# A change to a kernel

A Trainium2 kernel in raw Bass. Each change is traced through the code before it is run; then its result is given, and at the end why.

## The inputs

From the reference program:

~~~python
kernel_name = 'mk_audio_tower_d1_tok_audfeat2048_r4_40c506'
~~~

The reference program's inputs, by name, type and shape:

~~~text
x: float32 [64, 4096, 1]
L0_tok_W: float32 [512, 128]
L0_tok_b: float32 [512]
L0_attn_Wq: float32 [3, 512, 512]
L0_attn_Wk: float32 [3, 512, 512]
L0_attn_Wv: float32 [3, 512, 512]
L0_attn_fc_w: float32 [512, 512]
L0_attn_fc_b: float32 [512]
L0_ffn_gate_w: float32 [512, 8]
L0_ffn_w1: float32 [8, 512, 448]
L0_ffn_w2: float32 [8, 448, 512]
L0_ffn_w3: float32 [8, 512, 448]
L0_ffn_sw1: float32 [512, 448]
L0_ffn_sw2: float32 [448, 512]
L0_ffn_sw3: float32 [512, 448]
L0_ffn_expert_bias: float32 [8]
~~~

## The kernel

This version passes the check below. Parts that the changes do not touch are left out, as marked.

~~~python
import concourse.bass as bass
from concourse import mybir
from contextlib import ExitStack
BATCH, SAMPLES = 64, 4096
PATCH, STRIDE = 128, 64
SEQ = (SAMPLES - PATCH) // STRIDE + 1
PAD_SEQ = 64
DIM, HEADS, HID, EXPERTS, TOPK = 512, 3, 448, 8, 2
P, LOG_P = 128, 7
TOKENS = BATCH * PAD_SEQ
TILES = TOKENS // P
KT = DIM // P
HB = HID // KT
SLOT_TILES = (TOKENS * TOPK + TOPK * (P - 1) + (EXPERTS - TOPK) * P) // P
assert SLOT_TILES % 2 == 1
EPS = 1e-5
A1 = PATCH + 1
BLK = 2 * HID + DIM
CHUNKS = EXPERTS * KT
assert CHUNKS == TILES
W_WORDS = KT * BLK
RING_PLACES = 3
GW = HID + EXPERTS
def audio_tower(nc, x, tokWT, tokW, tokb, WqT, WkT, WvT, fcT, fcb, wpack, swpack, ebias, out):
    f32, f32r, u32 = mybir.dt.float32, mybir.dt.float32r, mybir.dt.uint32
    ALU, ACT, AX = mybir.AluOpType, mybir.ActivationFunctionType, mybir.AxisListType
    ctx = ExitStack()
    with ctx:
        def sb(name, shape, dt=f32):
            return ctx.enter_context(nc.sbuf_tensor(name, shape, dt))
        def sem(name):
            return ctx.enter_context(nc.semaphore(name))
        xn_dram = nc.dram_tensor("xn_rows", [TOKENS + P, DIM], f32, kind="Internal").ap()
        parts_dram = nc.dram_tensor("expert_parts", [CHUNKS, P, 2 * BLK], f32, kind="Internal").ap()
        def words_of(tensor):
            place = [0]
            def words(n, *dims, parts=P):
                a = place[0]
                place[0] += n
                assert place[0] <= tensor.shape[1], (place[0], tensor.shape)
                v = tensor[0:parts, a:a + n]
                if len(dims) == 2:
                    v = v.rearrange("p (a b) -> p a b", a=dims[0])
                if len(dims) == 3:
                    v = v.rearrange("p (a b c) -> p a b c", a=dims[0], b=dims[1])
                return v
            return words
        def both(name, shape, dt, name2, shape2, dt2, skip=0):
            start = (nc.sbuf_base + 31) // 32 * 32
            return sb(name, shape, dt), nc.alloc_sbuf_tensor_at(name2, shape2, dt2, offset=start + 4 * skip)
        PLACE = 2 * W_WORDS
        SW_WORDS = KT * GW + KT * HID + KT * DIM
        RING = 2 * PLACE + 2 * SW_WORDS
        assert 2 * SW_WORDS >= PLACE
        at = (nc.sbuf_base + 31) // 32 * 32
        ring = sb("ring", [P, RING], f32r)
        fold = nc.alloc_sbuf_tensor_at("fold", [P, 2 * PLACE], f32, offset=at)
        shared = nc.alloc_sbuf_tensor_at("shared", [P, 2 * SW_WORDS], f32r, offset=at + 4 * 2 * PLACE)
# ... lines 59 to 64 left out
        FOLDED = 3 * HEADS * KT * A1 + KT * A1 + A1 + KT
# ... lines 66 to 69 left out
        A_T = words(KT * A1, KT, A1)
# ... lines 71 to 80 left out
        def shared_part(half):
            o = half * SW_WORDS
            return (shared[:, o:o + KT * GW].rearrange("p (k h) -> p k h", k=KT),
                    shared[:, o + KT * GW:o + KT * (GW + HID)].rearrange("p (k h) -> p k h", k=KT),
                    shared[0:HB, o + KT * (GW + HID):o + SW_WORDS].rearrange("p (k d) -> p k d", k=KT))
        sw1g_hl, sw3_hl, sw2_hl = zip(shared_part(0), shared_part(1))
        F_hl = sb("F_hl", [P, 2, HEADS, DIM], f32r)
        tokWT_hl = sb("tokWT_hl", [P, 2, DIM], f32r)
        TAIL = HEADS + 2
# ... lines 90 to 93 left out
        GT = words(HEADS * P, HEADS, P)
# ... lines 95 to 98 left out
        S = words(A1)
# ... lines 100 to 103 left out
        PT = words(P)
# ... lines 105 to 116 left out
        U = sb("U", [P, HEADS, P])
# ... lines 118 to 123 left out
        xn = sb("xn", [P, DIM])
        xnT_hl = sb("xnT_hl", [P, 2, KT, P], f32r)
        gate_t = sb("gate_t", [P, HID])
        act = sb("act", [P, HID])
        hT_hl = sb("hT_hl", [P, 2, KT, P], f32r)
        acc = sb("acc", [P, DIM])
        tail_raw = acc[0:TAIL, :]
        tokWT_raw = xn
        ident = sb("ident", [P, P])
# ... lines 133 to 141 left out
        score = [sb(f"score{c}", [P, 1]) for c in range(2)]
        xg = [xn, h2]
        xgT_hl, rgate, ract, rhT_hl, y_sb = xnT_hl, gate_t, act, hT_hl, acc
        words = words_of(scratch)
        TE = TILES * EXPERTS
        def te():
            return words(TE, TILES, EXPERTS)
        z, prob, choice, eq, oh1, oh2, M, incl, pos = (te() for _ in range(9))
        tmp = te()
        rmx, rsum, v1, i1, v2, i2 = (words(TILES) for _ in range(6))
        C = TOPK * TILES
# ... lines 153 to 156 left out
        CG = 4
        LB = 4
        G = C // (LB * CG)
# ... lines 160 to 164 left out
        bank = [ctx.enter_context(nc.psum_tensor(f"bank{i}", [P, DIM], f32)) for i in range(8)]
# ... lines 166 to 171 left out
        w_hi, w_lo, w_F = sem("w_hi"), sem("w_lo"), sem("w_F")
        s_expert = [sem(f"s_expert{b}") for b in range(2)]
# ... lines 174 to 186 left out
        T = {n: sem(n) for n in names}
# ... lines 188 to 190 left out
        R = {n: sem(n) for n in names}
# ... lines 192 to 194 left out
        def part(hl, half):
            return hl[:, half].bitcast(f32)
        def patch_rows(row, n):
            return bass.AP(tensor=x.tensor, offset=row * STRIDE, ap=[[STRIDE, n], [1, PATCH]])
        @block.sync
        def _(sp):
# ... lines 201 to 213 left out
            def patches_in(i):
                sp.wait_ge(T["t_pt"], i)
                sp.wait_ge(T["t_patch"], i)
                sp.dma_start(next_patches, bass.AP(tensor=x.tensor, offset=i * (P * STRIDE),
                                                   ap=[[STRIDE, P], [1, PATCH]])).then_inc(s_patch, 16)
            def store_xn(i):
                sp.wait_ge(T["t_xn"], i + 1)
                sp.dma_start(xn_t[bass.ds(i, 1)].rearrange("a p d -> (a p) d"), xn[:]).then_inc(s_xnst, 16)
            def store_acc(i):
                sp.wait_ge(T["t_acc"], i + 1)
                sp.dma_start(out_t[bass.ds(i, 1)].rearrange("a p d -> (a p) d"), acc[:]).then_inc(s_accst, 16)
            def block_in(i):
                sp.wait_ge(c_lo, i)
                sp.dma_start(blk_raw, wpack[bass.ds(i, 1)].rearrange("a p w -> (a p) w")).then_inc(s_raw, 16)
            def parts_out(i):
                sp.wait_ge(c_lo, i + 1)
                sp.dma_start(parts_dram[bass.ds(i, 1)].rearrange("a p w -> (a p) w"),
                             blk_hl[:].bitcast(f32).rearrange("p h w -> p (h w)")).then_inc(s_cut, 16)
            sp.dma_start(next_patches, patch_rows(0, P)).then_inc(s_patch, 16)
            sp.wait_ge(s_folded, 1)
            sp.wait_ge(w_lo, 3)
            sp.dma_start(blk_raw, wpack[0]).then_inc(s_raw, 16)
            patches_in(1)
            store_xn(0)
# ... lines 238 to 259 left out
            sp.wait_ge(s_cut, 16 * CHUNKS)
            def load_expert(e):
                for k in range(KT):
                    o = (e % RING_PLACES) * PLACE + k * 2 * BLK
                    if e > 0 or k >= 2:
                        sp.wait_ge(s_expert[k % 2], 16 * ((e * KT + k) // 2))
                    sp.dma_start(ring[:, o:o + 2 * BLK].bitcast(f32), parts_dram[e * KT + k]).then_inc(
                        s_expert[k % 2], 16)
            load_expert(0)
            load_expert(1)
            sp.wait_ge(r_done, 1)
# ... lines 271 to 273 left out
            for e in range(RING_PLACES, EXPERTS):
                sp.wait_ge(R["e_yps"], sp.value_load(first_tile[0:1, e - 2:e - 1], min_val=1,
                                                     max_val=SLOT_TILES + 1))
                load_expert(e)
        @block.gpsimd
        def _(pool):
            n = [0]
            def link(ins):
                n[0] += 1
                ins.then_inc(s_pc, 1)
                pool.wait_ge(s_pc, n[0])
            nc.gpsimd.memset(ones[:], 1.0 / DIM).then_inc(s_ones, 1)
            link(nc.gpsimd.memset(ident[:], 0.0))
            link(nc.gpsimd.affine_select(out=ident[:], in_=ident[:], compare_op=ALU.not_equal, fill=1.0,
# ... lines 288 to 296 left out
            link(nc.gpsimd.memset(y0[0:TAIL, :].bitcast(f32), 1.0))
            link(nc.gpsimd.memset(y0[32:32 + TAIL, :].bitcast(f32), 1.0))
            link(nc.gpsimd.memset(tail[:].bitcast(f32), 0.0))
            link(nc.gpsimd.memset(hT_hl[:].bitcast(f32), 0.0))
            link(nc.gpsimd.memset(mask[:], 1.0))
            for spare in (PAD_SEQ - 1, P - 1):
                link(nc.gpsimd.affine_select(out=mask[:], in_=mask[:], compare_op=ALU.not_equal, fill=0.0,
# ... lines 304 to 325 left out
            def token_tile(i, attend, ffn, more=True):
                a, f = i + 1, i
                if attend:
                    pool.wait_ge(T["t_vare"], a + 1)
                    nc.gpsimd.tensor_tensor(rstd[:], varsum[:], neg_half[:], ALU.pow).then_inc(T["t_rstd"], 1)
                if not ffn:
                    routing_constants()
                if ffn:
                    pool.wait_ge(c_hi, f + 1)
                    nc.gpsimd.tensor_tensor(blk_hl[:, 1, :], blk_raw, part(blk_hl, 0), ALU.subtract).then_inc(c_lo, 1)
                if more:
                    pool.wait_ge(T["t_yps"], a + 1)
                    pool.wait_ge(s_patch, 16 * (a + 2))
                    pool.sem_inc(s_issue, 1)
                    nc.gpsimd.tensor_copy(patches[:, 0:PATCH], next_patches).then_inc(T["t_patch"], 1)
                if attend:
                    pool.wait_ge(T["t_var2"], a + 1)
                    nc.gpsimd.tensor_tensor(rstd2[:], var2[:], neg_half[:], ALU.pow).then_inc(T["t_rstd2"], 1)
# ... lines 344 to 352 left out
            def hival_rows(g, b):
                pool.wait_ge(r_oh, LB * g + b + 1)
                for m, v in enumerate((valf, probf)):
                    ins = nc.gpsimd.tensor_tensor(
                        hival[b][:, :, m * SLOT_TILES:(m + 1) * SLOT_TILES], hihot[b][:],
                        v[:, bass.ds((LB * g + b) * CG, CG)].unsqueeze(2).broadcast_to([P, CG, SLOT_TILES]), ALU.mult)
                ins.then_inc(r_hival, 1)
# ... lines 360 to 368 left out
            def gather(t, c, first=False):
                j = 2 * t + c
                if not first:
                    pool.wait_ge(R["e_xps"], j - 1)
                nc.gpsimd.tensor_copy(g_idx[c][:], slot_idx[:, bass.ds(j, 1)]).then_inc(R["e_gidx"], 1)
                pool.wait_ge(R["e_gidx"], j + 1)
                pool.sem_inc(s_issue, 1)
                pool.indirect_dma_start(out=xg[c][:], out_offset=None, in_=xn_dram[:, :],
                                        in_offset=bass.IndirectOffsetOnAxis(ap=g_idx[c][:, 0:1], axis=0)
                                        ).then_inc(s_gather[c], 16)
            def scores(t, c, first=False):
                j = 2 * t + c
                if not first:
                    pool.wait_ge(R["e_act"], j - 1)
                nc.gpsimd.tensor_copy(score[c][:], slot_score[:, bass.ds(j, 1)]).then_inc(R["e_idx"], 1)
            def scatter(j, first=False):
                if not first:
                    pool.wait_ge(s_scatter, 16 * j)
                nc.gpsimd.tensor_copy(s_idx[:], slot_idx[:, bass.ds(j, 1)]).then_inc(R["e_sidx"], 1)
                pool.wait_ge(R["e_sidx"], j + 1)
                pool.wait_ge(R["e_ysb"], j + 1)
                pool.sem_inc(s_issue, 1)
                pool.indirect_dma_start(out=out[:, :], out_offset=bass.IndirectOffsetOnAxis(ap=s_idx[:, 0:1], axis=0),
                                        in_=y_sb[:], in_offset=None, compute_op=ALU.add).then_inc(s_scatter, 16)
# ... lines 393 to 415 left out
        def _(act_e):
            A = nc.scalar.activation
# ... lines 418 to 437 left out
            def patches_out(a):
                act_e.wait_ge(T["t_pt"], a + 1)
                A(PT[:], bank[0][:, 0:P], ACT.Copy)
                A(PT_hl[:, 0, :], bank[0][:, 0:P], ACT.Copy).then_inc(T["t_ptsb"], 1)
            def token_tile(i, attend, ffn, more=True, looped=False):
                a, f = i + 1, i
                if ffn:
                    act_e.wait_ge(T["t_xtps"], f + 1)
                    A(xnT_hl[:, 0], bank[7][:].rearrange("p (k t) -> p k t", k=KT), ACT.Copy).then_inc(T["t_xtsb"], 1)
                if attend:
                    act_e.wait_ge(T["t_ups"], a + 1)
                    for h in range(HEADS):
                        ins = A(U[:, h, :], bank[1][:, h * P:(h + 1) * P], ACT.Identity, bias=g_col[:, h:h + 1])
                    ins.then_inc(T["t_usb"], 1)
                if ffn:
                    act_e.wait_ge(T["t_xn"], f + 1)
                    act_e.wait_ge(T["t_acc"], f)
                    if not looped:
                        act_e.wait_ge(s_zrow, 32)
                    A(h2[:], bank[4][:], ACT.Copy).then_inc(T["t_h2sb"], 1)
                    act_e.wait_ge(s_raw, 16 * (f + 1))
                    act_e.wait_ge(s_cut, 16 * f)
                    A(blk_hl[:, 0, :], blk_raw, ACT.Copy).then_inc(c_hi, 1)
                    act_e.wait_ge(T["t_h1ps"], f + 1)
                    A(gate_t[:], bank[5][:, 0:HID], ACT.Tanh, scale=0.5).then_inc(T["t_tanh"], 1)
                if attend:
                    act_e.wait_ge(T["t_nmx"], a + 1)
                    for h in range(HEADS):
                        ins = A(ex[:, h, :], s2[:, h, :], ACT.Exp, bias=nmx[:, h:h + 1], scale=rscale[:, 0:1],
                                accum_out=esum[:, h:h + 1])
                    ins.then_inc(T["t_exp"], 1)
                    act_e.wait_ge(T["t_yps"], a + 1)
                    A(YT_hl[:, 0], bank[3][:, 0:HEADS * P].rearrange("p (h t) -> p h t", h=HEADS),
                      ACT.Copy).then_inc(T["t_ysb"], 1)
                    act_e.wait_ge(T["t_y0ps"], a + 1)
                    for q in (0, 32):
                        ins = A(y0[q:q + HEADS, :], bank[1][0:HEADS, HEADS * P:(HEADS + 1) * P], ACT.Copy)
                    ins.then_inc(T["t_y0"], 1)
                if ffn:
                    act_e.wait_ge(T["t_htps"], f + 1)
                    A(hT_hl[0:HB, 0], bank[2][0:HB, :].rearrange("p (k t) -> p k t", k=KT), ACT.Copy).then_inc(T["t_htsb"], 1)
                if attend:
                    if more:
                        patches_out(a + 1)
# ... lines 482 to 491 left out
            def x_out(j):
                act_e.wait_ge(R["e_xps"], j + 1)
                act_e.wait_ge(R["e_h3ps"], j)
                act_e.wait_ge(R["e_xlo"], j)
                A(xgT_hl[:, 0], bank[0][:].rearrange("p (k t) -> p k t", k=KT), ACT.Copy).then_inc(R["e_xsb"], 1)
            def silu(t, c):
                j = 2 * t + c
                act_e.wait_ge(R["e_h1ps"], j + 1)
                act_e.wait_ge(R["e_idx"], j + 1)
                act_e.wait_ge(R["e_act"], j)
                A(rgate[:], bank[1][:, 0:HID], ACT.Silu, scale=score[c][:, 0:1]).then_inc(R["e_gate"], 1)
            def h_out(j):
                act_e.wait_ge(R["e_htps"], j + 1)
                act_e.wait_ge(R["e_hlo"], j)
                A(rhT_hl[0:HB, 0], bank[3][0:HB, :].rearrange("p (k t) -> p k t", k=KT), ACT.Copy).then_inc(R["e_htsb"], 1)
            x_out(0)
            silu(0, 0)
            x_out(1)
# ... lines 510 to 521 left out
        def _(dve):
            V = nc.vector
            n = [0]
            def link(ins):
                n[0] += 1
                ins.then_inc(s_dv, 1)
                dve.wait_ge(s_dv, n[0])
# ... lines 529 to 531 left out
            link(V.tensor_tensor(A_T[:], A_T[:], A_mean[:].unsqueeze(1).broadcast_to([P, KT, A1]), ALU.subtract))
            V.tensor_tensor(bc2[:].unsqueeze(2), A_T[:, :, PATCH:A1], A_T[:, :, PATCH:A1], ALU.mult).then_inc(s_cen, 1)
            dve.wait_ge(s_sps, 1)
            V.tensor_scalar(S[:], bank[1][:, 0:A1], 1.0 / DIM, None, ALU.mult)
# ... lines 536 to 539 left out
            link(V.tensor_copy(shared[:, 0:SW_WORDS], sw_raw))
            V.tensor_tensor(shared[:, SW_WORDS:], sw_raw, shared[:, 0:SW_WORDS].bitcast(f32),
                            ALU.subtract).then_inc(w_lo, 1)
            for h in range(HEADS):
                dve.wait_ge(s_gfe, h + 1)
                V.scalar_tensor_tensor(out=F_hl[:, 1, h, :], in0=bank[4 * (h % 2) + 2][:], scalar=1.0 / HEADS,
                                       in1=part(F_hl, 0)[:, h, :], op0=ALU.mult, op1=ALU.subtract).then_inc(w_F, 1)
            dve.wait_ge(w_hi, 1)
            V.tensor_tensor(tokWT_hl[:, 1, :], tokWT_raw[:], part(tokWT_hl, 0), ALU.subtract).then_inc(w_lo, 1)
            dve.wait_ge(w_hi, 2)
            V.tensor_tensor(tail[32:32 + TAIL, :], tail_raw, tail[0:TAIL, :].bitcast(f32), ALU.subtract).then_inc(w_lo, 1)
            dve.wait_ge(w_lo, 3)
            def token_tile(i, attend, ffn):
                a, f = i + 1, i
                def step(name, at, ins):
                    ins.then_inc(T[name], 1)
                    dve.wait_ge(T[name], at + 1)
                if attend:
# ... lines 558 to 565 left out
                    dve.wait_ge(T["t_rstd"], a + 1)
                    V.tensor_scalar(diag[:], ident[:], rstd[:, 0:1], None, ALU.mult).then_inc(T["t_diag"], 1)
                    V.tensor_scalar(rscale[:], rstd[:], float(DIM) ** -0.5, None, ALU.mult)
                    V.tensor_tensor(rmask[:], rstd[:], mask[:], ALU.mult).then_inc(T["t_rm"], 1)
# ... lines 570 to 573 left out
                if attend:
# ... lines 575 to 587 left out
                    dve.wait_ge(T["t_rm"], a + 1)
                    V.tensor_scalar(nmx[:], mx[:], rscale[:, 0:1], -1.0, ALU.mult, ALU.mult).then_inc(T["t_nmx"], 1)
                if ffn:
                    dve.wait_ge(T["t_tanh"], f + 1)
                    V.scalar_tensor_tensor(out=act[:], in0=gate_t[:], scalar=1.0, in1=bank[5][:, 0:HID],
                                           op0=ALU.add, op1=ALU.mult).then_inc(T["t_sact"], 1)
                    V.tensor_copy(logits[:, bass.ds(f, 1), :].rearrange("p a e -> p (a e)"),
                                  bank[5][:, HID:GW]).then_inc(T["t_lg"], 1)
                if attend:
                    dve.wait_ge(T["t_exp"], a + 1)
# ... lines 598 to 604 left out
                if ffn:
                    dve.wait_ge(T["t_sact"], f + 1)
                    dve.wait_ge(T["t_h3ps"], f + 1)
                    V.scalar_tensor_tensor(out=act[:], in0=bank[6][:, 0:HID], scalar=0.5, in1=act[:],
                                           op0=ALU.mult, op1=ALU.mult).then_inc(T["t_act"], 1)
                if attend:
                    dve.wait_ge(T["t_ysb"], a + 1)
# ... lines 612 to 614 left out
                    V.tensor_tensor(y0[64:64 + HEADS, :], bank[1][0:HEADS, HEADS * P:(HEADS + 1) * P],
                                    y0[0:HEADS, :].bitcast(f32), ALU.subtract).then_inc(T["t_ylo"], 1)
                if ffn:
                    dve.wait_ge(T["t_htsb"], f + 1)
                    V.tensor_tensor(hT_hl[0:HB, 1], bank[2][0:HB, :].rearrange("p (k t) -> p k t", k=KT),
                                    hT_hl[0:HB, 0].bitcast(f32), ALU.subtract).then_inc(T["t_hlo"], 1)
                if attend:
                    dve.wait_ge(T["t_h2ps"], a + 1)
                    V.bn_stats(stats[:], bank[4][:]).then_inc(T["t_stats"], 1)
# ... lines 624 to 630 left out
                    V.tensor_scalar(xn[:], bank[4][:], aggr[:, 0:1], rstd2[:, 0:1], ALU.subtract,
                                    ALU.mult).then_inc(T["t_xn"], 1)
                if ffn:
                    dve.wait_ge(T["t_ops"], f + 1)
                    dve.wait_ge(T["t_h2sb"], f + 1)
                    dve.wait_ge(s_accst, 16 * f)
# ... lines 637 to 643 left out
            def bc(col):
                return col.unsqueeze(2).broadcast_to([P, TILES, EXPERTS])
# ... lines 646 to 655 left out
            def best(v, i, oh, k):
                link(V.reduce_max(v[:], choice[:], axis=AX.X))
                link(V.tensor_tensor(eq[:], choice[:], bc(v[:]), ALU.is_ge))
                link(V.scalar_tensor_tensor(out=eq[:], in0=eq[:], scalar=-float(EXPERTS), in1=iota_e[:],
                                            op0=ALU.mult, op1=ALU.add))
                link(V.tensor_reduce(i[:], eq[:], axis=AX.X, op=ALU.min))
                link(V.tensor_scalar(i[:], i[:], float(EXPERTS), None, ALU.add))
                link(V.tensor_tensor(oh[:], iota_e[:], bc(i[:]), ALU.is_equal))
                link(V.tensor_tensor(tmp[:], oh[:], prob[:], ALU.mult))
                link(V.reduce_sum(prob_k[:, k, :], tmp[:], axis=AX.X))
# ... lines 666 to 710 left out
            def onehot_rows(g, b):
                cols = bass.ds((LB * g + b) * CG, CG)
                V.tensor_tensor(hihot[b][:], iota_s[:].unsqueeze(1).broadcast_to([P, CG, SLOT_TILES]),
                                hif[:, cols].unsqueeze(2).broadcast_to([P, CG, SLOT_TILES]),
                                ALU.is_equal)
                V.tensor_tensor(lowhot[b][:], iota_p[:].unsqueeze(1).broadcast_to([P, CG, P]),
                                lowf[:, cols].unsqueeze(2).broadcast_to([P, CG, P]), ALU.is_equal).then_inc(r_oh, 1)
            for b in range(LB):
                onehot_rows(0, b)
# ... lines 720 to 726 left out
            def gate(t, c):
                j = 2 * t + c
                dve.wait_ge(R["e_gate"], j + 1)
                dve.wait_ge(R["e_h3ps"], j + 1)
                dve.wait_ge(R["e_htps"], j)
                V.scalar_tensor_tensor(out=ract[:], in0=bank[2][:, 0:HID], scalar=score[c][:, 0:1], in1=rgate[:],
                                       op0=ALU.mult, op1=ALU.mult).then_inc(R["e_act"], 1)
            def y_out(j):
                dve.wait_ge(R["e_yps"], j + 2)
                dve.wait_ge(s_scatter, 16 * j)
                V.tensor_copy(y_sb[:], bank[4][:]).then_inc(R["e_ysb"], 1)
            def x_lo(j):
                dve.wait_ge(R["e_xsb"], j + 1)
                V.tensor_tensor(xgT_hl[:, 1], bank[0][:].rearrange("p (k t) -> p k t", k=KT), part(xgT_hl, 0),
                                ALU.subtract).then_inc(R["e_xlo"], 1)
            def h_lo(j):
                dve.wait_ge(R["e_htsb"], j + 1)
                V.tensor_tensor(rhT_hl[0:HB, 1], bank[3][0:HB, :].rearrange("p (k t) -> p k t", k=KT),
                                rhT_hl[0:HB, 0].bitcast(f32), ALU.subtract).then_inc(R["e_hlo"], 1)
            x_lo(0)
            gate(0, 0)
            x_lo(1)
# ... lines 749 to 764 left out
        def _(pe):
            MM = nc.tensor.matmul
# ... lines 767 to 790 left out
            for h in range(HEADS):
                QA, KA, VA = qkvA[:, h], qkvA[:, HEADS + h], qkvA[:, 2 * HEADS + h]
# ... lines 793 to 806 left out
            pe.wait_ge(s_const, 1)
            MM(bank[7][:, 0:HEADS], ones_row[0:1, :], g00[0:1, :], start=True, stop=True).then_inc(s_f128, 1)
            pe.wait_ge(w_F, HEADS)
            pe.wait_ge(w_lo, 3)
            def products(dst, pairs, lo_ready, start=True, stop=True, halfway=lambda: None):
                for n, (x, w) in enumerate(pairs):
                    if n == 2:
                        halfway()
                    MM(dst, x[0], w[0], start=start and n == 0, stop=False)
                    MM(dst, x[0], w[1], start=False, stop=False)
                lo_ready()
                for n, (x, w) in enumerate(pairs):
                    ins = MM(dst, x[1], w[0], start=False, stop=stop and n == len(pairs) - 1)
                return ins
            def transpose_patches(a):
                pe.wait_ge(s_patch, 16 * a + 16)
                pe.wait_ge(T["t_rbc"], a)
                nc.tensor.transpose(bank[0][:, 0:P], next_patches, ident[:]).then_inc(T["t_pt"], 1)
            def y0_product(a, h):
                ins = MM(bank[1][0:HEADS, HEADS * P:(HEADS + 1) * P], onehot_h[:, h, :], mixw[:, h, :],
                         start=h == 0, stop=h == HEADS - 1)
                if h == HEADS - 1:
                    ins.then_inc(T["t_y0ps"], 1)
            def token_tile(i, attend, ffn, more=True):
                a, f = i + 1, i
                if attend:
                    pe.wait_ge(T["t_ptsb"], a + 1)
                    MM(bank[0][:, P:P + A1], PT[:], S[:], start=True, stop=True).then_inc(T["t_sps"], 1)
                    MM(bank[0][:, 384:384 + HEADS], PT[:], g_row[:], start=True, stop=True).then_inc(T["t_cps"], 1)
                if ffn:
                    pe.wait_ge(T["t_xn"], f + 1)
# ... lines 838 to 882 left out
                if ffn:
                    pe.wait_ge(T["t_act"], f + 1)
                    if attend:
                        pe.wait_ge(T["t_s1"], a + 1)
                    for k in range(KT):
                        ins = nc.tensor.transpose(bank[2][0:HB, k * P:(k + 1) * P], act[:, k * HB:(k + 1) * HB], ident[:])
                    ins.then_inc(T["t_htps"], 1)
                    for h in range(HEADS if attend else 0):
                        y0_product(a, h)
                if attend:
                    pe.wait_ge(T["t_ysb"], a + 1)
                    products(bank[4][:], [([YT_hl[:, n, h, :] for n in range(2)], [F_hl[:, n, h, :] for n in range(2)])
                                          for h in range(HEADS)],
                             lambda: pe.wait_ge(T["t_ylo"], a + 1), start=False, stop=False)
                    MM(bank[4][:], y0[:], tail[:], start=False, stop=True).then_inc(T["t_h2ps"], 1)
                    if more:
                        transpose_patches(a + 1)
                if ffn:
                    pe.wait_ge(T["t_htsb"], f + 1)
                    pe.wait_ge(T["t_lg"], f + 1)
                    products(bank[5][:], [([hT_hl[0:HB, n, k, :] for n in range(2)], [w[:, k, :] for w in sw2_hl])
                                          for k in range(KT)],
                             lambda: pe.wait_ge(T["t_hlo"], f + 1)).then_inc(T["t_ops"], 1)
            transpose_patches(0)
            token_tile(-1, True, False)
            token_tile(0, True, True)
# ... lines 909 to 914 left out
            MM(bank[0][:, 0:TE], tri[:], Mf, start=True, stop=True)
            MM(bank[1][:, 0:TE], ones[:], Mf, start=True, stop=True).then_inc(r_rank, 1)
            def list_group(g, b, first, last):
                pe.wait_ge(r_hival, LB * g + b + 1)
                for c in range(CG):
                    ins = MM(bank[2][:, 0:2 * SLOT_TILES], lowhot[b][:, c, :], hival[b][:, c, :],
                             start=first and c == 0, stop=last and c == CG - 1)
                ins.then_inc(r_ohused, 1)
                return ins
# ... lines 924 to 928 left out
            for b in range(LB):
                list_group(G - 1, b, False, b == LB - 1)
            nc.tensor.transpose(bank[3][:, 0:P], ident[:], ident[:]).then_inc(r_list, 1)
            pe.wait_ge(r_done, 1)
            def transpose_rows(t, c):
                j = 2 * t + c
                pe.wait_ge(s_gather[c], 16 * t + 16)
                pe.wait_ge(R["e_xlo"], j)
                for k in range(KT):
                    ins = nc.tensor.transpose(bank[0][:, k * P:(k + 1) * P], xg[c][:, k * P:(k + 1) * P], ident[:])
                ins.then_inc(R["e_xps"], 1)
            def weights(place, k, offset, n, parts=P):
                o = place * PLACE + k * 2 * BLK + offset
                return [ring[0:parts, bass.ds(o + m * BLK, n)] for m in range(2)]
            def up(j, place, offset, dst, done):
                products(dst[:, 0:HID], [([xgT_hl[:, n, k, :] for n in range(2)], weights(place, k, offset, HID))
                                         for k in range(KT)],
                         lambda: pe.wait_ge(R["e_xlo"], j + 1)).then_inc(done, 1)
            def transpose_hidden(j):
                pe.wait_ge(R["e_act"], j + 1)
                pe.wait_ge(R["e_hlo"], j)
                for k in range(KT):
                    ins = nc.tensor.transpose(bank[3][0:HB, k * P:(k + 1) * P], ract[:, k * HB:(k + 1) * HB], ident[:])
                ins.then_inc(R["e_htps"], 1)
            def down(j, place):
                pe.wait_ge(R["e_htsb"], j + 1)
                pe.wait_ge(R["e_ysb"], j)
                products(bank[4][:], [([rhT_hl[0:HB, n, k, :] for n in range(2)], weights(place, k, 2 * HID, DIM, parts=HB))
                                      for k in range(KT)],
                         lambda: pe.wait_ge(R["e_hlo"], j + 1)).then_inc(R["e_yps"], 1)
            def place_of(j):
                return pe.value_load(tile_place[0:1, bass.ds(j, 1)], min_val=0, max_val=RING_PLACES - 1)
            def slot_tile(t, c, before=True, after=True):
                j = 2 * t + c
                e = pe.value_load(tile_expert[0:1, bass.ds(j, 1)], min_val=0, max_val=EXPERTS - 1)
                place = place_of(j)
                for b in range(2):
                    pe.wait_ge(s_expert[b], 16 * (KT // 2) * (e + 1))
                pe.wait_ge(R["e_xsb"], j + 1)
                if before:
                    pe.wait_ge(R["e_act"], j)
                up(j, place, 0, bank[1], R["e_h1ps"])
                if before:
                    transpose_hidden(j - 1)
                up(j, place, HID, bank[2], R["e_h3ps"])
                if after:
                    transpose_rows(t + c, 1 - c)
                if before:
                    down(j - 1, place_of(j - 1))
            nc.tensor.transpose(bank[4][:, 0:P], ident[:], ident[:]).then_inc(R["e_yps"], 1)
            transpose_rows(0, 0)
            slot_tile(0, 0, before=False)
# ... lines 981 to 987 left out
def kernel(x, L0_tok_W, L0_tok_b, L0_attn_Wq, L0_attn_Wk, L0_attn_Wv, L0_attn_fc_w, L0_attn_fc_b, L0_ffn_gate_w,
# ... lines 989 to 991 left out
    from concourse.bass_utils import run_bass_kernel_spmd
    def t(a):
        return np.ascontiguousarray(np.swapaxes(np.asarray(a), -1, -2))
    w1, w2, w3 = (np.asarray(w) for w in (L0_ffn_w1, L0_ffn_w2, L0_ffn_w3))
    wpack = np.zeros((EXPERTS, KT, P, BLK), w1.dtype)
    wpack[..., 0:HID] = w1.reshape(EXPERTS, KT, P, HID)
    wpack[..., HID:2 * HID] = w3.reshape(EXPERTS, KT, P, HID)
    wpack[:, :, 0:HB, 2 * HID:] = w2.reshape(EXPERTS, KT, HB, DIM)
    wpack = wpack.reshape(CHUNKS, P, BLK)
    swpack = np.zeros((P, KT * (GW + HID + DIM)), w1.dtype)
    up = swpack[:, 0:KT * GW].reshape(P, KT, GW)
    up[..., 0:HID] = np.asarray(L0_ffn_sw1).reshape(KT, P, HID).transpose(1, 0, 2)
    up[..., HID:] = np.asarray(L0_ffn_gate_w).reshape(KT, P, EXPERTS).transpose(1, 0, 2)
    swpack[:, 0:KT * GW] = up.reshape(P, KT * GW)
    swpack[:, KT * GW:KT * (GW + HID)] = np.asarray(L0_ffn_sw3).reshape(KT, P, HID).transpose(1, 0, 2).reshape(P, KT * HID)
    swpack[0:HB, KT * (GW + HID):] = np.asarray(L0_ffn_sw2).reshape(KT, HB, DIM).transpose(1, 0, 2).reshape(HB, KT * DIM)
    arrays = {
        "x": np.ascontiguousarray(np.asarray(x).reshape(-1)),
        "tokWT": t(L0_tok_W), "tokW": np.asarray(L0_tok_W), "tokb": np.asarray(L0_tok_b),
# ... lines 1011 to 1016 left out
    args = [nc.dram_tensor(f"in_{n}", a.shape, mybir.dt.from_np(a.dtype), kind="ExternalInput").ap()
            for n, a in arrays.items()]
    out = nc.dram_tensor("rows_out", (TOKENS + P, DIM), mybir.dt.float32, kind="ExternalOutput").ap()
# ... lines 1020 to 1024 left out
~~~

## The check

Each version is built for the chip and then run in the instruction-level simulator with its race detector on. The run must end, and the outputs must be finite and agree with the reference within bounds. A version can fail by a data race, a semaphore race, a deadlock, NaN or inf, wrong values, a read of memory that it has not written, or a refusal by the build. The simulator fills memory that was never written with NaN and refuses most reads of bytes that still belong to an earlier tile.

## Change 1, to the kernel above

~~~diff
--- before.py
+++ after.py
@@ -10,7 +10,9 @@
 TOKENS = BATCH * PAD_SEQ
 TILES = TOKENS // P
 KT = DIM // P
-HB = HID // KT
+FULL = HID // P
+REST = HID - FULL * P
+assert REST * 2 == P and FULL + 1 == KT
 SLOT_TILES = (TOKENS * TOPK + TOPK * (P - 1) + (EXPERTS - TOPK) * P) // P
 assert SLOT_TILES % 2 == 1
 EPS = 1e-5
@@ -20,6 +22,7 @@
 assert CHUNKS == TILES
 W_WORDS = KT * BLK
 RING_PLACES = 3
+EXPERT_DMAS = (2, 5)
 GW = HID + EXPERTS
 def audio_tower(nc, x, tokWT, tokW, tokb, WqT, WkT, WvT, fcT, fcb, wpack, swpack, ebias, out):
     f32, f32r, u32 = mybir.dt.float32, mybir.dt.float32r, mybir.dt.uint32
@@ -82,7 +85,7 @@
             o = half * SW_WORDS
             return (shared[:, o:o + KT * GW].rearrange("p (k h) -> p k h", k=KT),
                     shared[:, o + KT * GW:o + KT * (GW + HID)].rearrange("p (k h) -> p k h", k=KT),
-                    shared[0:HB, o + KT * (GW + HID):o + SW_WORDS].rearrange("p (k d) -> p k d", k=KT))
+                    shared[:, o + KT * (GW + HID):o + SW_WORDS].rearrange("p (k d) -> p k d", k=KT))
         sw1g_hl, sw3_hl, sw2_hl = zip(shared_part(0), shared_part(1))
         F_hl = sb("F_hl", [P, 2, HEADS, DIM], f32r)
         tokWT_hl = sb("tokWT_hl", [P, 2, DIM], f32r)
@@ -231,7 +234,7 @@
                              blk_hl[:].bitcast(f32).rearrange("p h w -> p (h w)")).then_inc(s_cut, 16)
             sp.dma_start(next_patches, patch_rows(0, P)).then_inc(s_patch, 16)
             sp.wait_ge(s_folded, 1)
-            sp.wait_ge(w_lo, 3)
+            sp.wait_ge(w_lo, 4)
             sp.dma_start(blk_raw, wpack[0]).then_inc(s_raw, 16)
             patches_in(1)
             store_xn(0)
@@ -260,11 +263,22 @@
             sp.wait_ge(s_cut, 16 * CHUNKS)
             def load_expert(e):
                 for k in range(KT):
+                    b = k % 2
+                    before = 16 * EXPERT_DMAS[b] * e + (16 if k >= 2 else 0)
+                    if before > 0:
+                        sp.wait_ge(s_expert[b], before)
                     o = (e % RING_PLACES) * PLACE + k * 2 * BLK
-                    if e > 0 or k >= 2:
-                        sp.wait_ge(s_expert[k % 2], 16 * ((e * KT + k) // 2))
-                    sp.dma_start(ring[:, o:o + 2 * BLK].bitcast(f32), parts_dram[e * KT + k]).then_inc(
-                        s_expert[k % 2], 16)
+                    src = parts_dram[e * KT + k]
+                    def part_in(p0, p1, to, a, n):
+                        sp.dma_start(ring[p0:p1, o + to:o + to + n].bitcast(f32), src[p0:p1, a:a + n]).then_inc(
+                            s_expert[b], 16)
+                    if k < FULL:
+                        part_in(0, P, 0, 0, 2 * BLK)
+                    else:
+                        part_in(0, REST, 0, 0, 2 * BLK)
+                        part_in(REST, P, 0, 0, 2 * HID)
+                        part_in(REST, P, 2 * HID, BLK + 2 * HID, DIM)
+                        part_in(REST, P, BLK, BLK, 2 * HID)
             load_expert(0)
             load_expert(1)
             sp.wait_ge(r_done, 1)
@@ -297,7 +311,6 @@
             link(nc.gpsimd.memset(y0[0:TAIL, :].bitcast(f32), 1.0))
             link(nc.gpsimd.memset(y0[32:32 + TAIL, :].bitcast(f32), 1.0))
             link(nc.gpsimd.memset(tail[:].bitcast(f32), 0.0))
-            link(nc.gpsimd.memset(hT_hl[:].bitcast(f32), 0.0))
             link(nc.gpsimd.memset(mask[:], 1.0))
             for spare in (PAD_SEQ - 1, P - 1):
                 link(nc.gpsimd.affine_select(out=mask[:], in_=mask[:], compare_op=ALU.not_equal, fill=0.0,
@@ -475,7 +488,7 @@
                     ins.then_inc(T["t_y0"], 1)
                 if ffn:
                     act_e.wait_ge(T["t_htps"], f + 1)
-                    A(hT_hl[0:HB, 0], bank[2][0:HB, :].rearrange("p (k t) -> p k t", k=KT), ACT.Copy).then_inc(T["t_htsb"], 1)
+                    A(hT_hl[:, 0], bank[2][:].rearrange("p (k t) -> p k t", k=KT), ACT.Copy).then_inc(T["t_htsb"], 1)
                 if attend:
                     if more:
                         patches_out(a + 1)
@@ -503,7 +516,7 @@
             def h_out(j):
                 act_e.wait_ge(R["e_htps"], j + 1)
                 act_e.wait_ge(R["e_hlo"], j)
-                A(rhT_hl[0:HB, 0], bank[3][0:HB, :].rearrange("p (k t) -> p k t", k=KT), ACT.Copy).then_inc(R["e_htsb"], 1)
+                A(rhT_hl[:, 0], bank[3][:].rearrange("p (k t) -> p k t", k=KT), ACT.Copy).then_inc(R["e_htsb"], 1)
             x_out(0)
             silu(0, 0)
             x_out(1)
@@ -540,6 +553,8 @@
             link(V.tensor_copy(shared[:, 0:SW_WORDS], sw_raw))
             V.tensor_tensor(shared[:, SW_WORDS:], sw_raw, shared[:, 0:SW_WORDS].bitcast(f32),
                             ALU.subtract).then_inc(w_lo, 1)
+            dve.wait_ge(w_lo, 1)
+            V.tensor_copy(sw2_hl[0][REST:P, FULL, :], sw2_hl[1][REST:P, FULL, :].bitcast(f32)).then_inc(w_lo, 1)
             for h in range(HEADS):
                 dve.wait_ge(s_gfe, h + 1)
                 V.scalar_tensor_tensor(out=F_hl[:, 1, h, :], in0=bank[4 * (h % 2) + 2][:], scalar=1.0 / HEADS,
@@ -548,7 +563,7 @@
             V.tensor_tensor(tokWT_hl[:, 1, :], tokWT_raw[:], part(tokWT_hl, 0), ALU.subtract).then_inc(w_lo, 1)
             dve.wait_ge(w_hi, 2)
             V.tensor_tensor(tail[32:32 + TAIL, :], tail_raw, tail[0:TAIL, :].bitcast(f32), ALU.subtract).then_inc(w_lo, 1)
-            dve.wait_ge(w_lo, 3)
+            dve.wait_ge(w_lo, 4)
             def token_tile(i, attend, ffn):
                 a, f = i + 1, i
                 def step(name, at, ins):
@@ -616,8 +631,8 @@
                                     y0[0:HEADS, :].bitcast(f32), ALU.subtract).then_inc(T["t_ylo"], 1)
                 if ffn:
                     dve.wait_ge(T["t_htsb"], f + 1)
-                    V.tensor_tensor(hT_hl[0:HB, 1], bank[2][0:HB, :].rearrange("p (k t) -> p k t", k=KT),
-                                    hT_hl[0:HB, 0].bitcast(f32), ALU.subtract).then_inc(T["t_hlo"], 1)
+                    V.tensor_tensor(hT_hl[:, 1], bank[2][:].rearrange("p (k t) -> p k t", k=KT),
+                                    part(hT_hl, 0), ALU.subtract).then_inc(T["t_hlo"], 1)
                 if attend:
                     dve.wait_ge(T["t_h2ps"], a + 1)
                     V.bn_stats(stats[:], bank[4][:]).then_inc(T["t_stats"], 1)
@@ -741,8 +756,8 @@
                                 ALU.subtract).then_inc(R["e_xlo"], 1)
             def h_lo(j):
                 dve.wait_ge(R["e_htsb"], j + 1)
-                V.tensor_tensor(rhT_hl[0:HB, 1], bank[3][0:HB, :].rearrange("p (k t) -> p k t", k=KT),
-                                rhT_hl[0:HB, 0].bitcast(f32), ALU.subtract).then_inc(R["e_hlo"], 1)
+                V.tensor_tensor(rhT_hl[:, 1], bank[3][:].rearrange("p (k t) -> p k t", k=KT),
+                                part(rhT_hl, 0), ALU.subtract).then_inc(R["e_hlo"], 1)
             x_lo(0)
             gate(0, 0)
             x_lo(1)
@@ -807,7 +822,7 @@
             pe.wait_ge(s_const, 1)
             MM(bank[7][:, 0:HEADS], ones_row[0:1, :], g00[0:1, :], start=True, stop=True).then_inc(s_f128, 1)
             pe.wait_ge(w_F, HEADS)
-            pe.wait_ge(w_lo, 3)
+            pe.wait_ge(w_lo, 4)
             def products(dst, pairs, lo_ready, start=True, stop=True, halfway=lambda: None):
                 for n, (x, w) in enumerate(pairs):
                     if n == 2:
@@ -818,6 +833,20 @@
                 for n, (x, w) in enumerate(pairs):
                     ins = MM(dst, x[1], w[0], start=False, stop=stop and n == len(pairs) - 1)
                 return ins
+            def transpose_channels(dst, h):
+                for k in range(FULL):
+                    nc.tensor.transpose(dst[:, k * P:(k + 1) * P], h[:, k * P:(k + 1) * P], ident[:])
+                return nc.tensor.transpose(dst[:, FULL * P:], h[:, FULL * P:].unsqueeze(1).broadcast_to([P, 2, REST]),
+                                           ident[:])
+            def down_products(dst, hT, w2, lo_ready):
+                for k in range(FULL):
+                    for m in range(2):
+                        MM(dst[:], hT[:, 0, k, :], w2(k, m), start=k == 0 and m == 0, stop=False)
+                MM(dst[:], hT[:, 0, FULL, :], w2(FULL, 0), start=False, stop=False)
+                lo_ready()
+                for k in range(FULL):
+                    MM(dst[:], hT[:, 1, k, :], w2(k, 0), start=False, stop=False)
+                return MM(dst[:], hT[0:REST, 1, FULL, :], w2(FULL, 0)[0:REST], start=False, stop=True)
             def transpose_patches(a):
                 pe.wait_ge(s_patch, 16 * a + 16)
                 pe.wait_ge(T["t_rbc"], a)
@@ -884,9 +913,7 @@
                     pe.wait_ge(T["t_act"], f + 1)
                     if attend:
                         pe.wait_ge(T["t_s1"], a + 1)
-                    for k in range(KT):
-                        ins = nc.tensor.transpose(bank[2][0:HB, k * P:(k + 1) * P], act[:, k * HB:(k + 1) * HB], ident[:])
-                    ins.then_inc(T["t_htps"], 1)
+                    transpose_channels(bank[2], act).then_inc(T["t_htps"], 1)
                     for h in range(HEADS if attend else 0):
                         y0_product(a, h)
                 if attend:
@@ -900,9 +927,8 @@
                 if ffn:
                     pe.wait_ge(T["t_htsb"], f + 1)
                     pe.wait_ge(T["t_lg"], f + 1)
-                    products(bank[5][:], [([hT_hl[0:HB, n, k, :] for n in range(2)], [w[:, k, :] for w in sw2_hl])
-                                          for k in range(KT)],
-                             lambda: pe.wait_ge(T["t_hlo"], f + 1)).then_inc(T["t_ops"], 1)
+                    down_products(bank[5], hT_hl, lambda k, m: sw2_hl[m][:, k, :],
+                                  lambda: pe.wait_ge(T["t_hlo"], f + 1)).then_inc(T["t_ops"], 1)
             transpose_patches(0)
             token_tile(-1, True, False)
             token_tile(0, True, True)
@@ -937,9 +963,9 @@
                 for k in range(KT):
                     ins = nc.tensor.transpose(bank[0][:, k * P:(k + 1) * P], xg[c][:, k * P:(k + 1) * P], ident[:])
                 ins.then_inc(R["e_xps"], 1)
-            def weights(place, k, offset, n, parts=P):
+            def weights(place, k, offset, n):
                 o = place * PLACE + k * 2 * BLK + offset
-                return [ring[0:parts, bass.ds(o + m * BLK, n)] for m in range(2)]
+                return [ring[:, bass.ds(o + m * BLK, n)] for m in range(2)]
             def up(j, place, offset, dst, done):
                 products(dst[:, 0:HID], [([xgT_hl[:, n, k, :] for n in range(2)], weights(place, k, offset, HID))
                                          for k in range(KT)],
@@ -947,15 +973,12 @@
             def transpose_hidden(j):
                 pe.wait_ge(R["e_act"], j + 1)
                 pe.wait_ge(R["e_hlo"], j)
-                for k in range(KT):
-                    ins = nc.tensor.transpose(bank[3][0:HB, k * P:(k + 1) * P], ract[:, k * HB:(k + 1) * HB], ident[:])
-                ins.then_inc(R["e_htps"], 1)
+                transpose_channels(bank[3], ract).then_inc(R["e_htps"], 1)
             def down(j, place):
                 pe.wait_ge(R["e_htsb"], j + 1)
                 pe.wait_ge(R["e_ysb"], j)
-                products(bank[4][:], [([rhT_hl[0:HB, n, k, :] for n in range(2)], weights(place, k, 2 * HID, DIM, parts=HB))
-                                      for k in range(KT)],
-                         lambda: pe.wait_ge(R["e_hlo"], j + 1)).then_inc(R["e_yps"], 1)
+                down_products(bank[4], rhT_hl, lambda k, m: weights(place, k, 2 * HID, DIM)[m],
+                              lambda: pe.wait_ge(R["e_hlo"], j + 1)).then_inc(R["e_yps"], 1)
             def place_of(j):
                 return pe.value_load(tile_place[0:1, bass.ds(j, 1)], min_val=0, max_val=RING_PLACES - 1)
             def slot_tile(t, c, before=True, after=True):
@@ -963,7 +986,7 @@
                 e = pe.value_load(tile_expert[0:1, bass.ds(j, 1)], min_val=0, max_val=EXPERTS - 1)
                 place = place_of(j)
                 for b in range(2):
-                    pe.wait_ge(s_expert[b], 16 * (KT // 2) * (e + 1))
+                    pe.wait_ge(s_expert[b], 16 * EXPERT_DMAS[b] * (e + 1))
                 pe.wait_ge(R["e_xsb"], j + 1)
                 if before:
                     pe.wait_ge(R["e_act"], j)
@@ -992,11 +1015,12 @@
     from concourse.bass_utils import run_bass_kernel_spmd
     def t(a):
         return np.ascontiguousarray(np.swapaxes(np.asarray(a), -1, -2))
+    rows2 = np.minimum(np.arange(KT * P), FULL * P + np.arange(KT * P) % REST)
     w1, w2, w3 = (np.asarray(w) for w in (L0_ffn_w1, L0_ffn_w2, L0_ffn_w3))
     wpack = np.zeros((EXPERTS, KT, P, BLK), w1.dtype)
     wpack[..., 0:HID] = w1.reshape(EXPERTS, KT, P, HID)
     wpack[..., HID:2 * HID] = w3.reshape(EXPERTS, KT, P, HID)
-    wpack[:, :, 0:HB, 2 * HID:] = w2.reshape(EXPERTS, KT, HB, DIM)
+    wpack[..., 2 * HID:] = w2[:, rows2].reshape(EXPERTS, KT, P, DIM)
     wpack = wpack.reshape(CHUNKS, P, BLK)
     swpack = np.zeros((P, KT * (GW + HID + DIM)), w1.dtype)
     up = swpack[:, 0:KT * GW].reshape(P, KT, GW)
@@ -1004,7 +1028,7 @@
     up[..., HID:] = np.asarray(L0_ffn_gate_w).reshape(KT, P, EXPERTS).transpose(1, 0, 2)
     swpack[:, 0:KT * GW] = up.reshape(P, KT * GW)
     swpack[:, KT * GW:KT * (GW + HID)] = np.asarray(L0_ffn_sw3).reshape(KT, P, HID).transpose(1, 0, 2).reshape(P, KT * HID)
-    swpack[0:HB, KT * (GW + HID):] = np.asarray(L0_ffn_sw2).reshape(KT, HB, DIM).transpose(1, 0, 2).reshape(HB, KT * DIM)
+    swpack[:, KT * (GW + HID):] = np.asarray(L0_ffn_sw2)[rows2].reshape(KT, P, DIM).transpose(1, 0, 2).reshape(P, KT * DIM)
     arrays = {
         "x": np.ascontiguousarray(np.asarray(x).reshape(-1)),
         "tokWT": t(L0_tok_W), "tokW": np.asarray(L0_tok_W), "tokb": np.asarray(L0_tok_b),
~~~

### Trace

1. Hunks in order.
- Constants: `HB` = 112 goes; `FULL` = 3, `REST` = 64. `EXPERT_DMAS = (2, 5)` is new.
- `shared_part`: `sw2` views take 128 partitions.
- SP: `w_lo` wait 3 becomes 4. `load_expert` issues one DMA for k = 0..2 and four for k = 3 on `s_expert`.
- Pool: the memset of `hT_hl` goes.
- ACT and DVE: copies and subtractions of `hT_hl`/`rhT_hl` cover 128 partitions of bank 2 or bank 3.
- DVE: new copy of the lo rows into the hi rows 64..127 of `sw2`, chunk 3, with a wait and an increment on `w_lo`; final wait 4.
- PE: `w_lo` wait 4; `transpose_channels`, `down_products`; `weights` loses `parts`; `s_expert` waits use the new counts.
- Host: `rows2` reorders `w2` and `sw2`.

2. Host rows. `rows2 = min(i, 384 + i % 64)`. At i = 0: min(0, 384) = 0. At i = 383: 383. At i = 384: 384 % 64 = 0, so 384. At i = 447: 447. At i = 448: 384. At i = 511: 447. The largest index is 447, inside 448 rows. Chunk 3, row r, holds channel 384 + r % 64. Reshapes are 8×512×512 into (8, 4, 128, 512) and 512×512 into (4, 128, 512); both fit. `wpack[..., 2 * HID:]` is 512 wide, as `BLK` = 1408.

3. Transposes. For k = 0..2 the columns k*128..k*128+127 of the activation go to the same columns of the bank. The last takes `h[:, 384:]`, [128, 64], repeated twice, 128 elements per partition, and writes `dst[:, 384:512]`, [128, 128]. Output partition r gets channel 384 + r % 64, which agrees with step 2. All 512 columns and 128 partitions are written.
Is a repeated, zero-step SBUF operand legal on PE? It steps along the free dimension only, dim 0 remains the partition step, and the Trainium skill's SBUF page asks for exactly that ("An operand's partitions come from dim 0 alone"). Operands are start address plus step/count pairs, so step 0, count 2 is expressible. The 128 stationary columns fit the array. The skill states no ban on a zero step, and whether the builder wants a 2-D input cannot be read from the printed lines; this remains a residual risk. Data and `ident` are both f32, output f32.

4. Products. In `down_products`, k = 0..2 multiply hi by hi weight and hi by lo weight. Chunk 3 uses all 128 rows: rows 0..63 are h_hi × w_hi, rows 64..127 need w_lo. After `lo_ready`, h_lo × w_hi for k = 0..2, then `hT[0:REST, 1, FULL, :]` with `[0:REST]`: h_lo × w_hi over 64 rows. The three terms per channel are each present once. Only the first MM has start=True, the last has stop=True and carries the increment, replacing 12 MMs by 3·2+1+3+1 = 11. The contraction counts are 128/128 and 64/64. The final one writes the same bank from a 64-row tile; could it collide with its predecessor? Its row groups overlap those of the 128-row product before it, and MATMULs start and complete in program order.

5. Ring contents for k = 3. Source layout per row is hi at 0..1407, lo at 1408..2815. DMA 1: rows 0..63, everything. DMA 2: rows 64..127, columns 0..895. DMA 3: destination 896..1407 from source 1408+896 = 2304..2815, the w2 lo. DMA 4: columns 1408..2303. Unwritten: rows 64..127, columns 2304..2815. Who reads those? `up` reads 0..895 and 1408..2303; `w2(3, 0)` reads 896..1407. `w2(3, 1)` is never called, and the second view built by `weights` is discarded by `[m]`. For k = 0..2 the full block is loaded. The four destinations are disjoint, so parallel completion is harmless.

6. `s_expert` counts. Index 0: k = 0 and k = 2, 32 per expert. Index 1: k = 1 once and k = 3 four times, 80 per expert.
- e = 0: k = 0, 1 do not wait; k = 2 waits 16 on [0]; k = 3 waits 16 on [1], then four DMAs take it to 80.
- e = 1: k = 0 waits 32, k = 1 waits 80, k = 2 waits 48, k = 3 waits 96, ending at 64 and 160.
- e = 3: k = 1 waits 240, k = 3 waits 256.
- e = 7: k = 3 waits 576, ending at 640.
Several DMAs in flight share [1]. Can PE pass early by mixing? PE waits 80(e+1), the sum of every increment of experts 0 to e; the next expert's k = 1 is issued only after SP has itself seen 80(e+1). Thus a partial count cannot fill it. PE wait on [0], 32(e+1), is guarded the same way.
Ring reuse still waits for `e_yps`, now incremented by the last MM of `down_products`, and the earlier MMs complete first.

7. Shared weights. DVE: `V.tensor_tensor(shared[:, SW_WORDS:]...)` increments `w_lo` to 1, then `dve.wait_ge(w_lo, 1)` closes both the read-after-write of lo and the overwrite of hi that the subtraction was reading. The copy writes partitions 64..127 of chunk 3 hi; input and output both start at 64. Increments then read 2 (copy), 3 (`tokWT_hl`), 4 (`tail`), all on DVE. Could another increment meet the wait for 1? The later printed ones are issued behind that wait. SP, DVE and PE wait for 4. SP's first `blk_raw` load therefore follows the copy. The copy's source is f32r-valued, so rewriting it as f32r loses nothing. The original 3 becoming 4 agrees with three old increments plus one.

8. Removed memset. Who writes `hT_hl` before its first read? `A(hT_hl[:, 0], bank[2][:]...)` after `t_htps`, all partitions and chunks; DVE writes `hT_hl[:, 1]` after `t_htsb`. PE reads hi after `t_htsb`, lo after `t_hlo`. The router phase does the same through `e_htsb` and `e_hlo`. `link` counts itself, so one fewer `s_pc` increment shifts nothing within Pool; the printed lines show no other engine waiting on `s_pc`.

9. Banks. Formerly rows 0..111 of banks 2 and 3 were written, which already touched the fourth quadrant. The waits before writing stay: `t_act` and `t_s1` for bank 2, `e_act` and `e_hlo` for bank 3. Each ACT copy precedes DVE's subtraction through `t_htsb`/`e_htsb`. Bank 5's wait on `t_lg` and bank 4's on `e_ysb` stay. The last transpose alone carries the increment; in-order MATMUL completion covers the three before it.

10. Names. `HB` no longer occurs in the printed lines outside the replaced ones; the omitted lines cannot be settled. `part` is defined before use. `w2(FULL, 0)[0:REST]` slices partitions of a 2-D view with a register column offset; its partition range is static. `dst[:]` works on the bank tensors passed in. The parts left out (kernel, routing_constants, scores, token_tile) are not judged.

11. Weighing. No fault follows from the printed lines. The riskiest new accesses are the broadcast transpose input, whose legality rests on the dim 0 rule, and the folded chunk 3, closed by `part_in(REST, P, 2 * HID, BLK + 2 * HID, DIM)` with `rows2`. For the shared copy the closing line is `dve.wait_ge(w_lo, 1)`. The forecast is a pass; a build refusal of the broadcast operand is the main remaining doubt.

Verdict before the run: it passes the check (chance of passing: 84 in 100).

### Result

The version was refused by the build.

~~~text
AssertionError: matmul: the stationary operand (lhsT) lowers to [[448, 128], [0, 2], [1, 64]], which must be a [K, M] pattern with exactly one free dimension (got 3 dims including the partition dim); slice or rearrange lhsT so its free dims merge (the compiler back end: "RHS AP can only have one free dimension")
  line 779, in audio_tower: @block.tensor
  line 934, in _: token_tile(0, True, True)
  line 916, in token_tile: transpose_channels(bank[2], act).then_inc(T["t_htps"], 1)
  line 839, in transpose_channels: return nc.tensor.transpose(dst[:, FULL * P:], h[:, FULL * P:].unsqueeze(1).broadcast_to([P, 2, REST]),
~~~

## Trying a fix

The message says that the stationary operand of a transpose lowers to `[[448, 128], [0, 2], [1, 64]]`. The 448 is the row step of `act`, with 128 partitions; `[0, 2]` is the repeat added by `unsqueeze(1).broadcast_to([P, 2, REST])`, and `[1, 64]` the 64 channels. A step of 0 and a step of 1 cannot merge, so two free dimensions remain where one is allowed. Step 3 took the dim 0 rule as enough and left the builder's shape rule as a doubt. The same helper serves `ract` and bank 3, so one repair mends both. It must fill rows 0..63 and 64..127 with channels 384..447 from contiguous slices. Channels 320..447 put the wanted ones in rows 64..127; a second transpose then overwrites rows 0..63. Both start at partition 0, and `act` needs no widening.

~~~diff
--- before.py
+++ after.py
@@ -837,6 +837,6 @@
                 for k in range(FULL):
                     nc.tensor.transpose(dst[:, k * P:(k + 1) * P], h[:, k * P:(k + 1) * P], ident[:])
-                return nc.tensor.transpose(dst[:, FULL * P:], h[:, FULL * P:].unsqueeze(1).broadcast_to([P, 2, REST]),
-                                           ident[:])
+                nc.tensor.transpose(dst[:, FULL * P:], h[:, HID - P:], ident[:])
+                return nc.tensor.transpose(dst[0:REST, FULL * P:], h[:, FULL * P:], ident[:])
             def down_products(dst, hT, w2, lo_ready):
                 for k in range(FULL):
~~~

`h[:, HID - P:]` is 320..447 and `h[:, FULL * P:]` is 384..447, each with one free dimension. The second transpose overwrites rows 0..63 in queue order and carries the only increment, so `t_htps` and `e_htps` keep their counts. New risk: two writes to the same bytes with no wait between, relying on PE order as accumulation does. The 64-row product in `down_products` and the register-offset slice were hidden behind this refusal. A pass is likely. Chance of passing: 80 in 100.

The patched version passed the check.

The pass confirms that contiguous slices of `act` and `ract` satisfy the builder, and that the register-offset slice and the 64-row product behind the refusal pass too; the patched version was not run on a chip. The patch cures the fault and keeps the folded contraction. It gives up the single transpose for the last chunk: each call issues five instead of four, and rows 0..63 of that chunk are written twice.

## Why change 1 failed

The deciding rule comes from the message: outside DoubleRow, the stationary operand of a transpose or matmul must lower to exactly one free dimension, once the free dims that can merge have merged. Before the change, `act[:, k * HB:(k + 1) * HB]` and the same slice of `ract` were plain column runs, which kept it. The builder meets the broadcast first in `token_tile(0, True, True)`, because `token_tile(-1, True, False)` skips the feed-forward branch.

On a chip. The build refuses this version, so no program exists and nothing reaches a chip.

The trace in hindsight. Step 3 reached the right line and settled it by the wrong rule. It asked whether "a repeated, zero-step SBUF operand" is legal on PE and answered from the dim 0 rule and the general step/count encoding. Those cover which partitions an operand reaches, not how many free dimensions a stationary operand may have.

The step even counted "128 stationary columns", so the role of the operand was known. Writing out the pattern from `act = sb("act", [P, HID])` would have shown two free dimensions that cannot merge, while every other printed transpose takes a whole view or a plain column slice. The doubt about a 2-D input pointed at the real fault, yet step 3 called it a residual risk. Step 11 is wrong where it says that the legality of the broadcast input rests on the dim 0 rule, and it left the build refusal as the main remaining doubt behind a forecast of a pass.

Of the deciding steps, 4, 6 and 7 hold: 11 products against 12, `s_expert` at 80 per expert on index 1, and `w_lo` at 4. The patched version passed with those lines unchanged.

To carry over. When a change gives a TensorE transpose or matmul outside DoubleRow a broadcast or rearranged stationary operand, write out its [step, count] list and check that everything after the partition pair merges into one free dimension. A repeat with step 0 before a run of 64 elements never merges.
